# Expert-dispatch scratch in DRAM: zero-fill of the token and result row buffers, with its semaphores and waits, taken out

A Trainium2 kernel in raw Bass, reviewed for correctness before it was run.

## The reference

~~~python
import numpy as np
import jax
import jax.numpy as jnp
def _softmax(x, axis=-1):
    return jax.nn.softmax(x, axis=axis)
def _gelu(x):
    return jax.nn.gelu(x, approximate=True)
def _silu(x):
    return jax.nn.silu(x)
def _sigmoid(x):
    return jax.nn.sigmoid(x)
def _layernorm(x, axis=-1, eps=1e-05):
    m = jnp.mean(x, axis=axis, keepdims=True)
    v = jnp.var(x, axis=axis, keepdims=True)
    return (x - m) / jnp.sqrt(v + eps)
def _scatter_add(tgt, idx, src, axis=0):
    return tgt.at[idx].add(src)
def _segment_sum(src, seg, n):
    return jax.ops.segment_sum(src, seg, n)
kernel_name = 'mk_macaron_d1_jaxref_r8_2f255a'
def setup_inputs(seed: int=0):
    np.random.seed(seed)
    _w = jnp.asarray
    def _L0_attn_setup():
        import jax, jax.numpy as jnp
        import numpy as np
        D_INNER = 256
        D_STATE = 16
        key = jax.random.key(seed)
        k1, k2 = jax.random.split(key)
        B, L = (4, 256)
        x = jax.random.normal(k1, (B, L, D_INNER), dtype=jnp.float32)
        A_init = jnp.arange(1, D_STATE + 1, dtype=jnp.float32)
        A_log = jnp.log(jnp.broadcast_to(A_init[None, :], (D_INNER, D_STATE)))
        D = jnp.ones((D_INNER,), dtype=jnp.float32)
        fan_in = D_INNER
        bound = 1.0 / np.sqrt(fan_in)
        W_xproj = jax.random.uniform(k2, (D_INNER + 2 * D_STATE, D_INNER), minval=-bound, maxval=bound, dtype=jnp.float32)
        return {'x': x, 'A_log': A_log, 'D': D, 'W_xproj': W_xproj}
    _L0_attn_in = _L0_attn_setup()
    def _L0_ffn_setup():
        import jax, jax.numpy as jnp
        import numpy as np
        E, TOPK, H, I, NSH = (8, 2, 256, 640, 2)
        B, S = (2, 128)
        key = jax.random.key(seed)
        ks = jax.random.split(key, 8)
        sc = 0.02
        return {'x': jax.random.normal(ks[0], (B, S, H), dtype=jnp.float32), 'w_router': jax.random.normal(ks[1], (E, H), dtype=jnp.float32), 'wg': jax.random.normal(ks[2], (E, I, H), dtype=jnp.float32) * sc, 'wu': jax.random.normal(ks[3], (E, I, H), dtype=jnp.float32) * sc, 'wd': jax.random.normal(ks[4], (E, H, I), dtype=jnp.float32) * sc, 'sg': jax.random.normal(ks[5], (NSH, I, H), dtype=jnp.float32) * sc, 'su': jax.random.normal(ks[6], (NSH, I, H), dtype=jnp.float32) * sc, 'sd': jax.random.normal(ks[7], (NSH, H, I), dtype=jnp.float32) * sc}
    _L0_ffn_in = _L0_ffn_setup()
    _d = {'L0_attn_x': _L0_attn_in['x'], 'L0_attn_A_log': _L0_attn_in['A_log'], 'L0_attn_D': _L0_attn_in['D'], 'L0_attn_W_xproj': _L0_attn_in['W_xproj'], 'L0_ffn_w_router': _L0_ffn_in['w_router'], 'L0_ffn_wg': _L0_ffn_in['wg'], 'L0_ffn_wu': _L0_ffn_in['wu'], 'L0_ffn_wd': _L0_ffn_in['wd'], 'L0_ffn_sg': _L0_ffn_in['sg'], 'L0_ffn_su': _L0_ffn_in['su'], 'L0_ffn_sd': _L0_ffn_in['sd']}
    _x0 = _d['L0_attn_x']
    _d['L0_attn_x'] = jax.random.normal(jax.random.fold_in(jax.random.key(seed), 1), (4, 256, 256), dtype=_x0.dtype)
    del _x0
    return _d
def reference(L0_attn_x, L0_attn_A_log, L0_attn_D, L0_attn_W_xproj, L0_ffn_w_router, L0_ffn_wg, L0_ffn_wu, L0_ffn_wd, L0_ffn_sg, L0_ffn_su, L0_ffn_sd):
    def _L0_attn_ref(x, A_log, D, W_xproj):
        import jax, jax.numpy as jnp
        import numpy as np
        D_INNER = 256
        D_STATE = 16
        Bsz, L, Dm = x.shape
        N = A_log.shape[1]
        x_proj = jnp.einsum('bld,ed->ble', x, W_xproj)
        dt = jax.nn.softplus(x_proj[..., :Dm])
        B_ssm = x_proj[..., Dm:Dm + N]
        C_ssm = x_proj[..., Dm + N:]
        A = -jnp.exp(A_log)
        def step(h, inp):
            x_t, dt_t, B_t, C_t = inp
            A_bar = jnp.exp(dt_t[..., None] * A)
            B_bar = dt_t[..., None] * B_t[:, None, :]
            h = A_bar * h + B_bar * x_t[..., None]
            y_t = jnp.einsum('bdn,bn->bd', h, C_t) + D * x_t
            return (h, y_t)
        xs = (jnp.swapaxes(x, 0, 1), jnp.swapaxes(dt, 0, 1), jnp.swapaxes(B_ssm, 0, 1), jnp.swapaxes(C_ssm, 0, 1))
        h0 = jnp.zeros((Bsz, Dm, N), dtype=x.dtype)
        _, ys = jax.lax.scan(step, h0, xs)
        return jnp.swapaxes(ys, 0, 1)
    def _L0_ffn_ref(x, w_router, wg, wu, wd, sg, su, sd):
        import jax, jax.numpy as jnp
        import numpy as np
        E, TOPK, H, I, NSH = (8, 2, 256, 640, 2)
        B, S = (2, 128)
        b, s, h = x.shape
        xt = x.reshape(-1, h)
        T = xt.shape[0]
        logits = jnp.einsum('th,eh->te', xt.astype(jnp.float32), w_router.astype(jnp.float32))
        scores = jax.nn.sigmoid(logits)
        topk_w, topk_i = jax.lax.top_k(scores, TOPK)
        topk_w = topk_w / jnp.sum(topk_w, axis=-1, keepdims=True)
        comb = jnp.zeros((T, E), dtype=xt.dtype)
        comb = comb.at[jnp.arange(T)[:, None], topk_i].add(topk_w.astype(xt.dtype))
        gate = jax.nn.silu(jnp.einsum('th,eih->tei', xt, wg))
        up = jnp.einsum('th,eih->tei', xt, wu)
        expert_out = jnp.einsum('tei,ehi->teh', gate * up, wd)
        out = jnp.einsum('te,teh->th', comb, expert_out)
        sgate = jax.nn.silu(jnp.einsum('th,jih->tji', xt, sg))
        sup = jnp.einsum('th,jih->tji', xt, su)
        out = out + jnp.einsum('tji,jhi->th', sgate * sup, sd)
        return out.reshape(b, s, h)
    x = L0_attn_x
    x = x + 0.5 * _L0_ffn_ref(_layernorm(x, axis=-1), L0_ffn_w_router, L0_ffn_wg, L0_ffn_wu, L0_ffn_wd, L0_ffn_sg, L0_ffn_su, L0_ffn_sd)
    x = x + _L0_attn_ref(_layernorm(x, axis=-1), L0_attn_A_log, L0_attn_D, L0_attn_W_xproj)
    x = x + 0.5 * _L0_ffn_ref(_layernorm(x, axis=-1), L0_ffn_w_router, L0_ffn_wg, L0_ffn_wu, L0_ffn_wd, L0_ffn_sg, L0_ffn_su, L0_ffn_sd)
    return x
_drawn_inputs = setup_inputs
def setup_inputs(seed=0):
    import zlib
    import numpy as np
    out = dict(_drawn_inputs(seed))
    spreads = {'L0_attn_D': (1.0, 0.2)}
    factors = {'L0_ffn_w_router': 4.585, 'L0_ffn_wg': 3.966, 'L0_ffn_wu': 3.882, 'L0_ffn_wd': 3.939}
    for name, (base, spread) in spreads.items():
        noise = np.random.default_rng([zlib.crc32(name.encode()), seed]).standard_normal(out[name].shape)
        drawn = base * np.exp(spread * noise) if base else spread * noise
        out[name] = jnp.asarray(drawn.astype(out[name].dtype))
    for name, factor in factors.items():
        out[name] = (out[name] * factor).astype(out[name].dtype)
    return out
~~~

## The kernel before

This version passed the check below.

Parts that the change does not touch are left out, as marked.

~~~python
import concourse.bass as bass
from concourse import mybir
from contextlib import ExitStack
P = 128
B, L, H = 4, 256, 256
N = 16
E, I, NSH = 8, 640, 2
HALF = 512
TT = HALF // P
KC = H // P
IC = I // P
GU = 2 * I
NE = E + NSH
XE = H + 2 * N
WHOLE = 5
GROUP = 32
MIXED = [(5, 5, 5), (0, 0, 2), (1, 1, 3), (6, 6, 7)]
MT = len(MIXED)
STATIC0 = WHOLE * P
FREE0 = STATIC0 + MT * 3 * GROUP
OWN = [g for tile in MIXED for g in tile]
ROOM = [(P if e < WHOLE else 0) + GROUP * OWN.count(e) for e in range(E)]
GROUPS_MAX = 30
OVER_MAX = GROUPS_MAX - MT
ROWS = -(-(FREE0 + GROUPS_MAX * GROUP + P - GROUP) // P) * P
CLEARED = ROWS // P
OVER_ROW = FREE0 + MT * GROUP
OVER_CLEARED = (ROWS - OVER_ROW) // P
STEPS = 16
FILL = 12
BASE = [P * e if e < WHOLE else STATIC0 + GROUP * OWN.index(e) for e in range(E)]
STEP = [STATIC0 + GROUP * OWN.index(e) - P - P * e if e < WHOLE and e in OWN else 0 for e in range(E)]
OVER = [FREE0 - ROOM[e] - BASE[e] - STEP[e] for e in range(E)]
SHARED = [[("shared", E + k, t) for t in range(TT)] for k in range(NSH)]
ROUTED = [("whole", e, e) for e in range(WHOLE)] + [("mixed", None, m) for m in range(MT)]
ORDERS = [SHARED[0] + SHARED[1][:2] + ROUTED + SHARED[1][2:],
          SHARED[0] + SHARED[1][:1] + ROUTED + SHARED[1][1:],
          SHARED[0] + SHARED[1][:2] + ROUTED + SHARED[1][2:],
          SHARED[0] + ROUTED + SHARED[1]]
SEGS = len(ORDERS)
SEG_TILES = len(ORDERS[0])
TILES = SEGS * SEG_TILES
LIST = [tile for order in ORDERS for tile in order]
DIRECT = [set(range(TT + 2)), {0, 1}, {0, 1}, {j for j in range(SEG_TILES) if ORDERS[3][j][0] == "shared"}]
def kind_of(n):
    return LIST[n][0]
def expert_of(n):
    return LIST[n][1]
def index_of(n):
    return LIST[n][2]
def routed(n):
    return kind_of(n) != "shared"
def segment(n):
    return n // SEG_TILES
def first_routed(s):
    return s * SEG_TILES + [t[0] for t in ORDERS[s]].index("whole")
def last_routed(s):
    return s * SEG_TILES + max(j for j, t in enumerate(ORDERS[s]) if t[0] == "mixed")
def loaded(n):
    return n % SEG_TILES not in DIRECT[segment(n)]
def turned(n):
    return sum(1 for m in range(n + 1) if loaded(m))
def first_shared_load(s):
    some = [n for n in range(s * SEG_TILES, (s + 1) * SEG_TILES) if loaded(n) and not routed(n)]
# ... lines 65 to 77 left out
HALVES = KC * N
PER_TILE = 3
SLOTS = 3
S1, S2, S3 = SEG_TILES, 2 * SEG_TILES, 3 * SEG_TILES
SCHEDULE = [
# ... lines 83 to 107 left out
NORM = {key: k for k, key in enumerate(x[1:] for x in SCHEDULE if x[0] == "N1")}
def build(nc, x_in, alog_in, d_in, wx_in, wr_in, wg_in, wu_in, wd_in, sg_in, su_in, sd_in,
# ... lines 110 to 112 left out
    ALU = mybir.AluOpType
    ACT = mybir.ActivationFunctionType
    AX = mybir.AxisListType
    xg_dram = [nc.dram_tensor(f"xg_rows{s}", [TT * P + ROWS, H], fp32, kind="Internal").ap() for s in range(2)]
    yg_dram = [nc.dram_tensor(f"yg_rows{s}", [ROWS, H], fp32, kind="Internal").ap() for s in range(2)]
    bc_dram = nc.dram_tensor("bc_rows", [2, 2 * N, HALF], fp32, kind="Internal").ap()
    ctx = ExitStack()
    with ctx:
        def sb(name, shape, dt=fp32):
            return ctx.enter_context(nc.sbuf_tensor(name, shape, dt))
        def sem(name):
            return ctx.enter_context(nc.semaphore(name))
# ... lines 125 to 128 left out
        wx = sb("wx", [P, KC, XE])
        wr = sb("wr", [P, KC, GROUP])
        ident = sb("ident", [P, P])
        upper = sb("upper", [P, P])
# ... lines 133 to 161 left out
        turned_logits = hh[:, 1, 0:P]
        zeros = bcb[:, 0, 0, 0:H]
        over = hh[:, 0, 0:GROUPS_MAX * E].rearrange("p (j e) -> p j e", e=E)
        needs = hh[:, 0, GROUPS_MAX * E:(GROUPS_MAX + STEPS) * E].rearrange("p (e c) -> p e c", c=STEPS)
# ... lines 166 to 172 left out
        sc = sb("sc", [P, TT, E])
        eq = sb("eq", [P, TT, E])
        one1 = sb("one1", [P, TT, E])
        one2 = sb("one2", [P, TT, E])
        both = sb("both", [P, TT, E])
        tot = sb("tot", [P, TT, E])
        pre = sb("pre", [P, TT + 1, E])
        nt = sb("nt", [P, E])
        cum = sb("cum", [P, E])
        ebase = sb("ebase", [P, E])
        tf = sb("tf", [P, GROUPS_MAX])
        m1 = sb("m1", [P, TT])
        m2 = sb("m2", [P, TT])
        kk = sb("kk", [P, TT])
        wgt = sb("wgt", [P, SEGS, 2, TT])
        pos = sb("pos", [P, SEGS, 2, TT], i32)
        ypos = sb("ypos", [P, SEGS, 2, TT], i32)
        ps = ctx.enter_context(nc.psum_tensor("ps", [P, 8 * 512], fp32))
        def gup(p):
            return ps[:, p * 1536:p * 1536 + GU]
        def outp(p):
            return ps[:, p * 1536 + 1280:(p + 1) * 1536]
        bank6 = ps[:, 6 * 512:7 * 512]
        bank7 = ps[:, 7 * 512:8 * 512]
        both_banks = ps[:, 6 * 512:8 * 512]
        state_banks = both_banks.rearrange("p (d t) -> p d t", d=KC)
        def hidden_turned(p):
            return ps[:, p * 1536:p * 1536 + I]
        def rows_turned(p):
            return ps[:, p * 1536 + 768:p * 1536 + 1024]
        s_cst = sem("s_cst")
        s_par = sem("s_par")
        s_xin = sem("s_xin")
        s_xin2 = sem("s_xin2")
        s_w = [[sem(f"s_w{e}_{k}") for k in range(3)] for e in range(NE)]
        s_zero = sem("s_zero")
        s_clr = [sem(f"s_clr{s}") for s in range(3)]
        s_ones = sem("s_ones")
        s_rows = [sem(f"s_rows{s}") for s in range(SEGS)]
        s_alog = sem("s_alog")
        s_aneg = sem("s_aneg")
        s_a = sem("s_a")
        s_rkc = sem("s_rkc")
        s_ach = sem("s_ach")
        s_dch = sem("s_dch")
        s_var = sem("s_var")
        s_pow = sem("s_pow")
        s_xn = sem("s_xn")
        s_xnp = sem("s_xnp")
        s_xnt = sem("s_xnt")
        s_lg = sem("s_lg")
        s_neg = sem("s_neg")
        s_ex = sem("s_ex")
        s_oh = sem("s_oh")
        s_rk = sem("s_rk")
        s_pos = sem("s_pos")
        s_dest = sem("s_dest")
        s_sc = [sem(f"s_sc{s}") for s in range(SEGS)]
        s_gat = [sem(f"s_gat{t}") for t in range(TT)]
        s_comb = sem("s_comb")
        s_dtr = sem("s_dtr")
        s_lnp = sem("s_lnp")
        s_dt = sem("s_dt")
        s_dtx = sem("s_dtx")
        s_bcp = sem("s_bcp")
        s_bcs = sem("s_bcs")
        s_bcd = [sem(f"s_bcd{k}") for k in range(2)]
        s_boot = sem("s_boot")
        s_bcl = [sem(f"s_bcl{k}") for k in range(SLOTS)]
        s_skip = sem("s_skip")
        s_ab = sem("s_ab")
        s_bx = sem("s_bx")
        s_scan = sem("s_scan")
        s_hc = sem("s_hc")
        s_acc = sem("s_acc")
        s_yt = sem("s_yt")
        s_yadd = sem("s_yadd")
        s_xg = [sem(f"s_xg{k}") for k in range(2)]
        s_lgc = sem("s_lgc")
        s_gate = sem("s_gate")
        s_up = sem("s_up")
        s_tanh = sem("s_tanh")
        s_h = sem("s_h")
        s_tr6 = sem("s_tr6")
        s_tr = sem("s_tr")
        s_ht = sem("s_ht")
        s_xtc = sem("s_xtc")
        s_dn = sem("s_dn")
        s_ev = sem("s_ev")
        s_y = [sem(f"s_y{k}") for k in range(2)]
        s_fin = sem("s_fin")
        s_none = sem("s_none")
        s_odone = sem("s_odone")
        over_sems = ("oxg", "otr", "oxt", "ogu", "otanh", "oa", "oh", "ohp", "oht", "odn", "oev", "oy")
        s_o = [{name: sem(f"s_{name}{s}") for name in over_sems} for s in range(SEGS)]
        N_CST = 6
        N_SC = 2 * TT * 16
        EARLY = (E + 1, 0)
        LATE = {3: (1, 2), 4: (3, 4), 5: (5,), 6: (6,), 7: (7,)}
        def weights_of(e):
            g, u, d, k = (wg_in, wu_in, wd_in, e) if e < E else (sg_in, su_in, sd_in, e - E)
            return ((w_gu4[:, e, :, 0:I], g[k]), (w_gu4[:, e, :, I:GU], u[k]), (w_dn4[:, e, :, :], d[k]))
        block = ctx.enter_context(nc.Block())
        @block.sync
        def _(sp):
            sp.dma_start(xres[:, 0:TT, :], x_in[0:HALF, :].rearrange("(t p) h -> p t h", p=P)).then_inc(s_xin, 16)
            for dst, src in ((ident[:, :], ident_in), (wr[:, :, :], wr_in), (keys[:, :, :], keys_in),
                             (upper[:, :], upper_in), (slots[:, :], slots_in), (plan[:, :], plan_in)):
                sp.dma_start(dst, src).then_inc(s_cst, 16)
            for k, (dst, src) in enumerate(weights_of(E)):
                sp.dma_start(dst, src).then_inc(s_w[E][k], 16)
            sp.wait_ge(s_zero, 1)
            sp.dma_start(xg_dram[0][TT * P:TT * P + CLEARED * P, :].rearrange("(p a) h -> p a h", p=P),
                         zeros.rearrange("p (a h) -> p a h", a=1).to_broadcast([P, CLEARED, H])
                         ).then_inc(s_clr[0], 16)
            for dst, src in ((aneg[:, :], alog_in), (dpar[:, :], d_in), (wx[:, :, :], wx_in)):
                sp.dma_start(dst, src).then_inc(s_par, 16)
            sp.dma_start(xres[:, TT:, :], x_in[HALF:, :].rearrange("(t p) h -> p t h", p=P)).then_inc(s_xin2, 16)
            def load_weights(e):
                for k, (dst, src) in enumerate(weights_of(e)):
                    sp.dma_start(dst, src).then_inc(s_w[e][k], 16)
            def load_rows(n):
                q, m, rows = n % 2, index_of(n), xg_dram[segment(n) % 2]
                if kind_of(n) == "mixed":
                    a, b = TT * P + FREE0 + m * GROUP, TT * P + STATIC0 + m * 3 * GROUP
                    sp.dma_start(xg[0:GROUP, q, :], rows[a:a + GROUP, :]).then_inc(s_xg[q], 16)
                    sp.dma_start(xg[GROUP:P, q, :], rows[b:b + 3 * GROUP, :]).then_inc(s_xg[q], 16)
                else:
                    a = m * P if kind_of(n) == "shared" else (TT + m) * P
                    sp.dma_start(xg[:, q, :], rows[a:a + P, :]).then_inc(s_xg[q], 16)
            def store_rows(n):
                q, m, rows = n % 2, index_of(n), yg_dram[segment(n) % 2]
                if segment(n) >= 2 and n == first_routed(segment(n)):
                    sp.wait_ge(s_comb, TT * (segment(n) - 1))
                sp.wait_ge(s_ev, n + 1)
                if kind_of(n) == "mixed":
                    a, b = FREE0 + m * GROUP, STATIC0 + m * 3 * GROUP
                    sp.dma_start(rows[a:a + GROUP, :], ob[0:GROUP, q, :]).then_inc(s_y[q], 16)
                    sp.dma_start(rows[b:b + 3 * GROUP, :], ob[GROUP:P, q, :]).then_inc(s_y[q], 16)
                else:
                    sp.dma_start(rows[m * P:(m + 1) * P, :], ob[:, q, :]).then_inc(s_y[q], 16)
            def fetch_rows(m):
                if m >= TILES or not loaded(m):
                    return
                s = segment(m)
                if m == first_shared_load(s):
                    sp.wait_ge(s_rows[s], 16)
                if m == first_routed(s):
                    sp.wait_ge(s_sc[s], N_SC)
                if turned(m - 2):
                    sp.wait_ge(s_tr, turned(m - 2))
                load_rows(m)
            def body(n):
                near = n + 4 < TILES and segment(n + 4) == segment(n)
                if near:
                    fetch_rows(n + 4)
                if routed(n):
                    store_rows(n)
                if not near:
                    fetch_rows(n + 4)
            def load_bc(h, m):
                sp.dma_start(bcs[m % SLOTS], bc_dram[h].rearrange("(c m) t -> m c t", c=2)[m:m + 1]
                             .to_broadcast([P, 2, HALF])).then_inc(s_bcl[m % SLOTS], 16)
            def states(first, n, part, h):
                for g in half_states(first, n, part):
                    m = g // KC + SLOTS
                    if g % KC == KC - 1 and m < N:
                        sp.wait_ge(s_hc, HALVES * h + g + 1)
                        load_bc(h, m)
            for step in SCHEDULE:
                kind = step[0]
                if kind == "start":
                    for e in EARLY:
                        load_weights(e)
                elif kind == "tiles":
                    for n in range(step[1], step[2]):
                        body(n)
                elif kind == "second":
                    body(step[1])
                elif kind == "scan":
                    first, last, h = step[1:]
                    sp.wait_ge(s_bcd[h], 16)
                    for s in range(2):
                        sp.wait_ge(s_clr[s], 16)
                    sp.wait_ge(s_clr[2], 32)
                    for m in range(SLOTS):
                        if m == SLOTS - 1:
                            sp.wait_ge(s_rows[1 + h], 16)
                            sp.wait_ge(s_sc[1 + h], N_SC)
                        load_bc(h, m)
                    for n in range(first, last):
                        states(first, n, 0, h)
                        body(n)
                        states(first, n, 1, h)
                elif kind == "O":
                    s = step[1]
                    o = s_o[s]
                    sp.wait_ge(s_pos, s + 1)
                    sp.wait_ge(s_sc[s], N_SC)
                    if s > 0:
                        sp.wait_ge(s_comb, TT * s)
                        sp.wait_ge(s_yadd, min(s, 2))
                    more = sp.value_load(limit[0:1, s:s + 1], min_val=0, max_val=OVER_MAX)
                    with sp.If(more > 0):
                        with sp.Fori(0, OVER_MAX) as i:
                            with sp.If(more > i):
                                sp.dma_start(xg_o, xg_dram[s % 2][bass.ds(i * GROUP + (TT * P + FREE0 + MT * GROUP), P), :]
                                             ).then_inc(o["oxg"], 16)
                                sp.wait_ge(o["otr"], i + 1)
                                sp.sem_inc(s_none, 1)
                            with sp.Else():
                                sp.sem_inc(s_none, 1)
                            sp.sem_inc(s_none, 1)
                    with sp.Else():
                        sp.sem_inc(s_none, 1)
                elif kind == "C" and step[1] == 2 and step[3] == TT:
                    sp.wait_ge(s_comb, 3 * TT)
                    sp.dma_start(out[0:HALF, :].rearrange("(t p) h -> p t h", p=P), xres[:, 0:TT, :]).then_inc(s_fin, 16)
                elif kind == "C" and step[1] == 3 and step[3] == TT:
                    sp.wait_ge(s_comb, 4 * TT)
                    sp.wait_ge(s_ev, TILES - 1)
# ... lines 394 to 399 left out
        def _(pe):
# ... lines 401 to 414 left out
            def gate_up_mixed(n, free, c0, c1):
                p = n % 2
                for a in range(c0, c1, 512):
                    b = min(a + 512, c1)
                    for k in range(KC):
                        for j in range(4):
                            r = j * GROUP
                            if j == 0:
                                w = w_gu[:, bass.ds(free * (KC * GU) + (k * GU + a), b - a)]
                            else:
                                w = w_gu4[:, MIXED[index_of(n)][j - 1], k, a:b]
                            last = nc.tensor.matmul(gup(p)[r:r + GROUP, a:b], xt[:, p, k, r:r + GROUP], w,
                                                    start=(k == 0), stop=(k == KC - 1))
                return last
# ... lines 429 to 436 left out
            def down_mixed(n, free):
                p = n % 2
                for c in range(IC):
                    for j in range(4):
                        r = j * GROUP
                        if j == 0:
                            w = w_dn[:, bass.ds(free * (IC * H) + c * H, H)]
                        else:
                            w = w_dn4[:, MIXED[index_of(n)][j - 1], c, :]
                        ins = nc.tensor.matmul(outp(p)[r:r + GROUP, :], hb[:, p, c * P + r:c * P + r + GROUP], w,
                                               start=(c == 0), stop=(c == IC - 1))
                return ins
            def turn_rows(rows, dst):
                for k in range(KC):
                    last = nc.tensor.transpose(dst[:, k * P:(k + 1) * P], rows[:, k * P:(k + 1) * P], ident[:, :])
                return last
            def turn_hidden(h, dst):
                for c in range(IC):
                    ins = nc.tensor.transpose(dst[:, c * P:(c + 1) * P], h[:, c * P:(c + 1) * P], ident[:, :])
                return ins
            def free_expert(s, group):
# ... lines 458 to 511 left out
            def overflow(s):
# ... lines 513 to 516 left out
                with pe.If(more > 0):
# ... lines 518 to 520 left out
                    with pe.Fori(0, OVER_MAX) as i:
                        with pe.If(more > i):
                            e = free_expert(s, MT + i)
                            pe.wait_ge(o["oxg"], 16 * (i + 1))
                            turn_rows(xg_o, rows_turned(q)).then_inc(o["otr"], 1)
# ... lines 526 to 546 left out
                with pe.Else():
                    pe.sem_inc(s_none, 1)
            pe.wait_ge(s_zero, 1)
            pe.wait_ge(s_ones, 2)
            for _ in range(FILL):
                nc.tensor.matmul(gup(0)[:, 0:H], ones[:, :], zeros, start=True, stop=True)
            pe.wait_ge(s_cst, 16 * N_CST)
            for step in SCHEDULE:
# ... lines 555 to 567 left out
                elif kind == "R1":
                    s = step[1]
                    pe.wait_ge(s_xnt, 2 * (NORM["P", s] + 1))
                    for d in range(KC):
                        for t in range(TT):
                            last = nc.tensor.matmul(bank6[t * GROUP:(t + 1) * GROUP, 0:P], wr[:, d, :],
                                                    xnt[:, d, t * P:(t + 1) * P], start=(d == 0), stop=(d == KC - 1))
                    last.then_inc(s_lg, 1)
# ... lines 576 to 630 left out
                elif kind == "O":
                    overflow(step[1])
        @block.scalar
        def _(act):
            chain = [0]
            def link(ins):
                chain[0] += 1
                ins.then_inc(s_ach, 1)
                act.wait_ge(s_ach, chain[0])
            def tanh(n):
                p = n % 2
                act.wait_ge(s_gate, n + 1)
                nc.scalar.activation(hb[:, p, :], gup(p)[:, 0:I], ACT.Tanh, scale=0.5).then_inc(s_tanh, 1)
            def first(n):
                q = n % 2
                if kind_of(n) == "mixed":
                    act.wait_ge(s_tr6, mixed_upto(n))
                    if n + 2 < TILES:
                        act.wait_ge(s_tr, turned(n + 2))
                    nc.scalar.activation(hb[:, q, :], hidden_turned(q), ACT.Copy).then_inc(s_ht, 1)
                if n + 1 < TILES:
                    if n > 0:
                        act.wait_ge(s_dn, n)
                    tanh(n + 1)
            def second(n):
                q = n % 2
                if n + 2 < TILES and loaded(n + 2):
                    act.wait_ge(s_tr, turned(n + 2))
                    nc.scalar.activation(xt[:, q, :, :].rearrange("p k m -> p (k m)"), rows_turned(q),
                                         ACT.Copy).then_inc(s_xtc, 1)
                if routed(n):
                    act.wait_ge(s_dn, n + 1)
                    before = moves(n - 1, q, routed)
                    if before:
                        act.wait_ge(s_y[q], 16 * before)
                    nc.scalar.activation(ob[:, q, :], outp(q), ACT.Copy).then_inc(s_ev, 1)
            def clear(dst, count, done):
                act.dma_start(dst.rearrange("(p a) h -> p a h", p=P),
                              zeros.rearrange("p (a h) -> p a h", a=1).to_broadcast([P, count, H])).then_inc(done, 16)
            def send_late(n):
                for e in LATE.get(n, ()):
                    for k, (dst, src) in enumerate(weights_of(e)):
                        act.dma_start(dst, src).then_inc(s_w[e][k], 16)
                if n == 9:
                    act.wait_ge(s_zero, 1)
                    clear(xg_dram[1][TT * P:TT * P + CLEARED * P, :], CLEARED, s_clr[1])
                if n == 10:
                    for k in range(2):
                        clear(yg_dram[k][OVER_ROW:, :], OVER_CLEARED, s_clr[2])
            def body(n):
                first(n)
                second(n)
                send_late(n)
            def overflow(s):
                o = s_o[s]
                q = last_ahead_of_overflow(s) % 2
                act.wait_ge(s_pos, s + 1)
                more = act.value_load(limit[0:1, s:s + 1], min_val=0, max_val=OVER_MAX)
                with act.If(more > 0):
                    act.wait_ge(s_clr[2], 32)
                    with act.Fori(0, OVER_MAX) as i:
                        with act.If(more > i):
                            act.wait_ge(o["otr"], i + 1)
                            nc.scalar.activation(xt_o.rearrange("p k m -> p (k m)"), rows_turned(q),
                                                 ACT.Copy).then_inc(o["oxt"], 1)
                            act.wait_ge(o["ogu"], i + 1)
                            nc.scalar.activation(hb_o, gup(q)[:, 0:I], ACT.Tanh, scale=0.5).then_inc(o["otanh"], 1)
                            act.wait_ge(o["ohp"], i + 1)
                            nc.scalar.activation(hb_o, hidden_turned(q), ACT.Copy).then_inc(o["oht"], 1)
                            act.wait_ge(o["odn"], i + 1)
                            nc.scalar.activation(ob_o, outp(q), ACT.Copy).then_inc(o["oev"], 1)
                            act.wait_ge(o["oev"], i + 1)
                            act.dma_start(yg_dram[s % 2][bass.ds(i * GROUP + (FREE0 + MT * GROUP), GROUP), :], ob_o[0:GROUP, :]
                                          ).then_inc(o["oy"], 16)
                            act.wait_ge(o["oy"], 16 * (i + 1))
                            act.sem_inc(s_none, 1)
                        with act.Else():
                            act.sem_inc(s_none, 1)
                        act.sem_inc(s_none, 1)
                with act.Else():
                    act.sem_inc(s_none, 1)
                act.sem_inc(s_odone, 1)
            def states(first, n, part, h):
                for g in half_states(first, n, part):
                    m, d = g // KC, g % KC
                    if g == KC:
                        act.wait_ge(s_dtx, KC * (h + 1))
                        for k in range(KC):
                            ins = nc.scalar.activation(xnt[:, k, :], xnt[:, k, :], ACT.Copy, scale=dpar[:, k:k + 1])
                        ins.then_inc(s_skip, 1)
                    if m == 0:
                        act.wait_ge(s_dt, KC * h + d + 1)
                    else:
                        act.wait_ge(s_hc, HALVES * h + g - KC + 1)
                    bank = state_banks[:, d, :].rearrange("p (b t) -> p b t", b=2)
                    nc.scalar.activation(bank[:, :, 0:1], pre[:, 0, 0:2].rearrange("p (b t) -> p b t", t=1), ACT.Copy)
# ... lines 727 to 759 left out
                    start, last, h = step[1:]
                    for n in range(start, last):
                        states(start, n, 0, h)
                        body(n)
                        states(start, n, 1, h)
                elif kind == "first":
                    first(step[1])
                elif kind == "scored":
                    exponentials(step[2])
                    first(step[1])
                elif kind == "second":
                    second(step[1])
                    send_late(step[1])
                elif kind == "O":
                    overflow(step[1])
        @block.gpsimd
        def _(pool):
            nc.gpsimd.memset(mhalf[:, :], -0.5).then_inc(s_ones, 1)
            pool.wait_ge(s_ones, 2)
            for step in SCHEDULE:
                kind = step[0]
                if kind == "N1":
                    pool.wait_ge(s_var, NORM[step[1:]] + 1)
                    nc.gpsimd.tensor_tensor(rs[:, :], ve[:, :], mhalf[:, :], ALU.pow).then_inc(s_pow, 1)
                elif kind == "N2":
                    if step[1] == "P" and first_shared_load(step[2]) is not None:
                        s = step[2]
                        pool.wait_ge(s_xn, TT * (NORM["P", s] + 1))
                        if s >= 2:
                            pool.wait_ge(s_tr, turned((s - 1) * SEG_TILES - 1))
                        pool.dma_start(xg_dram[s % 2][0:HALF, :].rearrange("(t p) h -> p t h", p=P),
                                       xn["P"]).then_inc(s_rows[s], 16)
                elif kind == "S":
                    s, part = step[1:]
                    if part == 1:
                        pool.wait_ge(s_sc[s], N_SC // 2)
                    elif s < 2:
                        pool.wait_ge(s_clr[s], 16)
                    elif s == 2:
                        for t in range(TT):
                            pool.wait_ge(s_gat[t], 2 * 16 * s)
                    pool.wait_ge(s_dest, s + 1)
                    for t in range(part * (TT // 2), (part + 1) * (TT // 2)):
                        for j in range(2):
                            nc.gpsimd.indirect_dma_start(
                                out=xg_dram[s % 2],
                                out_offset=bass.IndirectOffsetOnAxis(ap=pos[:, s, j, t:t + 1], axis=0),
                                in_=xn["P"][:, t, :], in_offset=None).then_inc(s_sc[s], 16)
                elif kind == "G":
                    s = step[1]
                    for q in range(2):
                        pool.wait_ge(s_y[q], 16 * moves(last_routed(s), q, routed))
                    pool.wait_ge(s_odone, s + 1)
                    if s == 2:
                        pool.wait_ge(s_sc[3], N_SC)
                    pool.wait_ge(s_clr[2], 32)
                    if s > 0:
                        pool.wait_ge(s_comb, TT * s)
                        pool.wait_ge(s_yadd, min(s, 2))
                    for t in range(TT):
                        for j in range(2):
                            nc.gpsimd.indirect_dma_start(
                                out=gat[:, t, j, :], out_offset=None, in_=yg_dram[s % 2],
                                in_offset=bass.IndirectOffsetOnAxis(ap=ypos[:, s, j, t:t + 1], axis=0)
                                ).then_inc(s_gat[t], 16)
                        if t == TT // 2 - 1:
                            for u in range(TT // 2):
                                pool.wait_ge(s_gat[u], 2 * 16 * (s + 1))
                elif kind == "X1":
                    h = step[1]
                    pool.wait_ge(s_bcs, h + 1)
                    pool.dma_start(bc_dram[h].rearrange("n (t l) -> t n l", t=TT),
                                   hh[:, 0, 0:P]).then_inc(s_bcd[h], 16)
                elif kind == "scan":
                    h = step[3]
                    def input_of(g):
                        m, d = g // KC, g % KC
                        pool.wait_ge(s_bcl[m % SLOTS], 16 * slot_loads(h, m))
                        if m > 0:
                            pool.wait_ge(s_scan, HALVES * h + g - KC + 1)
                        nc.gpsimd.tensor_tensor(bx[:, d, :], dtx[:, d, :], bcs[m % SLOTS][:, 0, :],
                                                ALU.mult).then_inc(s_bx, 1)
                    for g in range(KC):
                        pool.wait_ge(s_dtx, KC * h + g + 1)
                        input_of(g)
                    for g in range(HALVES):
                        d = g % KC
                        if g + KC < HALVES:
                            input_of(g + KC)
                        pool.wait_ge(s_hc, HALVES * h + g + 1)
                        if g == 0:
                            pool.wait_ge(s_skip, h + 1)
                        pool.wait_ge(s_acc, HALVES * h + max(g - KC + 1, 0))
                        nc.gpsimd.tensor_tensor(xnt[:, d, :], xnt[:, d, :], hh[:, d, :], ALU.add).then_inc(s_acc, 1)
        @block.vector
        def _(dve):
# ... lines 856 to 860 left out
            def over_e(ap):
                return ap.rearrange("p (t a) -> p t a", a=1).to_broadcast([P, TT, E])
            def over_t(ap, count=TT):
                return ap.rearrange("p (a e) -> p a e", a=1).to_broadcast([P, count, E])
            def hidden(n):
                p = n % 2
# ... lines 867 to 964 left out
            def route_rows(s):
# ... lines 966 to 970 left out
                for t in range(TT):
                    link(nc.vector.tensor_tensor(pre[:, t + 1, :], pre[:, t, :], tot[:, t, :], ALU.add))
                link(nc.vector.scalar_tensor_tensor(out=nt[:, :], in0=pre[:, TT, :], scalar=1.0 / GROUP,
                                                    in1=room_groups, op0=ALU.mult, op1=ALU.subtract))
                link(nc.vector.tensor_tensor(needs, nt[:, :].rearrange("p (e a) -> p e a", a=1)
                                             .to_broadcast([P, E, STEPS]), slots[:, 0:STEPS].rearrange("p (a c) -> p a c", a=1)
                                             .to_broadcast([P, E, STEPS]), ALU.is_gt))
                link(nc.vector.tensor_reduce(nt[:, :], needs, AX.X, ALU.add))
                link(nc.vector.tensor_tensor_scan(cum[:, :], ones[:, 0:E], nt[:, :], 0.0, ALU.mult, ALU.add))
                link(nc.vector.tensor_tensor(ebase[:, :], cum[:, :], nt[:, :], ALU.subtract))
                link(nc.vector.scalar_tensor_tensor(out=ebase[:, :], in0=ebase[:, :], scalar=float(GROUP), in1=over_on,
                                                    op0=ALU.mult, op1=ALU.add))
                link(nc.vector.tensor_tensor(eq[:, :, :], eq[:, :, :], pre[:, 0:TT, :], ALU.add))
# ... lines 984 to 998 left out
                link(nc.vector.tensor_tensor(
                    over, slots[:, :].rearrange("p (j a) -> p j a", a=1).to_broadcast([P, GROUPS_MAX, E]),
                    over_t(cum[:, :], GROUPS_MAX), ALU.is_ge))
                link(nc.vector.tensor_reduce(tf[:, :], over, AX.X, ALU.add))
                nc.vector.tensor_scalar(limit[0:1, s:s + 1], cum[0:1, E - 1:E], float(-MT), 0.0, ALU.add, ALU.max)
                nc.vector.tensor_scalar(table[0:1, s % 2 * GROUPS_MAX:(s % 2 + 1) * GROUPS_MAX], tf[0:1, :],
                                        float(E - 1), None, ALU.min).then_inc(s_pos, 1)
            def combine(s, t0, t1):
# ... lines 1007 to 1020 left out
                if s < 2:
                    link(nc.vector.bn_stats(st[:, t1 - 1, :], x[:, t1 - 1, :]))
            nc.vector.memset(zeros, 0.0).then_inc(s_zero, 1)
            nc.vector.memset(pre[:, 0, :], 0.0).then_inc(s_boot, 1)
            link(nc.vector.memset(ones[:, :], 1.0))
# ... lines 1026 to 1029 left out
            dve.wait_ge(s_ones, 2)
            done = 0
            for step in SCHEDULE:
                kind = step[0]
# ... lines 1034 to 1052 left out
                elif kind == "C":
                    dve.wait_ge(s_ev, done)
                    combine(*step[1:])
                elif kind == "X1":
# ... lines 1057 to 1074 left out
                elif kind == "tiles":
                    for n in range(step[1], step[2]):
                        body(n)
                    done = step[2]
                elif kind == "scan":
                    start, last, h = step[1:]
                    for n in range(start, last):
# ... lines 1082 to 1086 left out
                        states(behind, h)
                    done = last
                elif kind == "first":
                    first(step[1])
# ... lines 1091 to 1093 left out
                elif kind == "second":
                    second(step[1])
                    done = step[1] + 1
                elif kind == "O":
                    overflow(step[1])
def kernel(L0_attn_x, L0_attn_A_log, L0_attn_D, L0_attn_W_xproj, L0_ffn_w_router, L0_ffn_wg, L0_ffn_wu,
# ... lines 1100 to 1108 left out
    slot = np.broadcast_to(np.arange(GROUPS_MAX, dtype=np.float32), (P, GROUPS_MAX))
    room_groups = [r // GROUP for r in ROOM]
    plan = np.concatenate([np.asarray(v, np.float32).ravel() for v in (ROOM, BASE, STEP, OVER, room_groups)])
    plan = np.broadcast_to(plan, (P, plan.size))
    ins = {
        "x": np.asarray(L0_attn_x).reshape(B * L, H),
        "alog": np.swapaxes(np.asarray(L0_attn_A_log).reshape(KC, P, N), 0, 1).reshape(P, KC * N),
        "d": np.asarray(L0_attn_D).reshape(KC, P).T,
        "wx": split_in(L0_attn_W_xproj), "wr": np.pad(split_in(L0_ffn_w_router), ((0, 0), (0, 0), (0, GROUP - E))),
        "wg": split_in(L0_ffn_wg), "wu": split_in(L0_ffn_wu), "wd": split_in(L0_ffn_wd),
        "sg": split_in(L0_ffn_sg), "su": split_in(L0_ffn_su), "sd": split_in(L0_ffn_sd),
# ... lines 1120 to 1125 left out
    args = [nc.dram_tensor("in_" + k, v.shape, mybir.dt.from_np(v.dtype), kind="ExternalInput").ap() for k, v in ins.items()]
    out = nc.dram_tensor("out", (B * L, H), mybir.dt.float32, kind="ExternalOutput").ap()
# ... lines 1128 to 1131 left out
~~~

## The change

The kernel scatters normalised tokens into per-expert row slots in DRAM, runs the experts tile by tile, and gathers the result rows back by position. This version drops the zero-fill of `xg_dram` and of the overflow rows of `yg_dram`, on the ground that padding slots are never gathered and each expert row is computed independently. It removes the clearing DMAs, the `s_clr` semaphores and every wait on them. The queues and the first scatters then start earlier and DRAM traffic falls.

~~~diff
--- before.py
+++ after.py
@@ -22,11 +22,8 @@
 ROOM = [(P if e < WHOLE else 0) + GROUP * OWN.count(e) for e in range(E)]
 GROUPS_MAX = 30
 OVER_MAX = GROUPS_MAX - MT
 ROWS = -(-(FREE0 + GROUPS_MAX * GROUP + P - GROUP) // P) * P
-CLEARED = ROWS // P
-OVER_ROW = FREE0 + MT * GROUP
-OVER_CLEARED = (ROWS - OVER_ROW) // P
 STEPS = 16
 FILL = 12
 BASE = [P * e if e < WHOLE else STATIC0 + GROUP * OWN.index(e) for e in range(E)]
 STEP = [STATIC0 + GROUP * OWN.index(e) - P - P * e if e < WHOLE and e in OWN else 0 for e in range(E)]
@@ -205,9 +202,8 @@
         s_xin = sem("s_xin")
         s_xin2 = sem("s_xin2")
         s_w = [[sem(f"s_w{e}_{k}") for k in range(3)] for e in range(NE)]
         s_zero = sem("s_zero")
-        s_clr = [sem(f"s_clr{s}") for s in range(3)]
         s_ones = sem("s_ones")
         s_rows = [sem(f"s_rows{s}") for s in range(SEGS)]
         s_alog = sem("s_alog")
         s_aneg = sem("s_aneg")
@@ -280,12 +276,8 @@
                              (upper[:, :], upper_in), (slots[:, :], slots_in), (plan[:, :], plan_in)):
                 sp.dma_start(dst, src).then_inc(s_cst, 16)
             for k, (dst, src) in enumerate(weights_of(E)):
                 sp.dma_start(dst, src).then_inc(s_w[E][k], 16)
-            sp.wait_ge(s_zero, 1)
-            sp.dma_start(xg_dram[0][TT * P:TT * P + CLEARED * P, :].rearrange("(p a) h -> p a h", p=P),
-                         zeros.rearrange("p (a h) -> p a h", a=1).to_broadcast([P, CLEARED, H])
-                         ).then_inc(s_clr[0], 16)
             for dst, src in ((aneg[:, :], alog_in), (dpar[:, :], d_in), (wx[:, :, :], wx_in)):
                 sp.dma_start(dst, src).then_inc(s_par, 16)
             sp.dma_start(xres[:, TT:, :], x_in[HALF:, :].rearrange("(t p) h -> p t h", p=P)).then_inc(s_xin2, 16)
             def load_weights(e):
@@ -351,11 +343,8 @@
                     body(step[1])
                 elif kind == "scan":
                     first, last, h = step[1:]
                     sp.wait_ge(s_bcd[h], 16)
-                    for s in range(2):
-                        sp.wait_ge(s_clr[s], 16)
-                    sp.wait_ge(s_clr[2], 32)
                     for m in range(SLOTS):
                         if m == SLOTS - 1:
                             sp.wait_ge(s_rows[1 + h], 16)
                             sp.wait_ge(s_sc[1 + h], N_SC)
@@ -663,21 +652,12 @@
                     before = moves(n - 1, q, routed)
                     if before:
                         act.wait_ge(s_y[q], 16 * before)
                     nc.scalar.activation(ob[:, q, :], outp(q), ACT.Copy).then_inc(s_ev, 1)
-            def clear(dst, count, done):
-                act.dma_start(dst.rearrange("(p a) h -> p a h", p=P),
-                              zeros.rearrange("p (a h) -> p a h", a=1).to_broadcast([P, count, H])).then_inc(done, 16)
             def send_late(n):
                 for e in LATE.get(n, ()):
                     for k, (dst, src) in enumerate(weights_of(e)):
                         act.dma_start(dst, src).then_inc(s_w[e][k], 16)
-                if n == 9:
-                    act.wait_ge(s_zero, 1)
-                    clear(xg_dram[1][TT * P:TT * P + CLEARED * P, :], CLEARED, s_clr[1])
-                if n == 10:
-                    for k in range(2):
-                        clear(yg_dram[k][OVER_ROW:, :], OVER_CLEARED, s_clr[2])
             def body(n):
                 first(n)
                 second(n)
                 send_late(n)
@@ -686,9 +666,8 @@
                 q = last_ahead_of_overflow(s) % 2
                 act.wait_ge(s_pos, s + 1)
                 more = act.value_load(limit[0:1, s:s + 1], min_val=0, max_val=OVER_MAX)
                 with act.If(more > 0):
-                    act.wait_ge(s_clr[2], 32)
                     with act.Fori(0, OVER_MAX) as i:
                         with act.If(more > i):
                             act.wait_ge(o["otr"], i + 1)
                             nc.scalar.activation(xt_o.rearrange("p k m -> p (k m)"), rows_turned(q),
@@ -792,10 +771,8 @@
                 elif kind == "S":
                     s, part = step[1:]
                     if part == 1:
                         pool.wait_ge(s_sc[s], N_SC // 2)
-                    elif s < 2:
-                        pool.wait_ge(s_clr[s], 16)
                     elif s == 2:
                         for t in range(TT):
                             pool.wait_ge(s_gat[t], 2 * 16 * s)
                     pool.wait_ge(s_dest, s + 1)
@@ -811,9 +788,8 @@
                         pool.wait_ge(s_y[q], 16 * moves(last_routed(s), q, routed))
                     pool.wait_ge(s_odone, s + 1)
                     if s == 2:
                         pool.wait_ge(s_sc[3], N_SC)
-                    pool.wait_ge(s_clr[2], 32)
                     if s > 0:
                         pool.wait_ge(s_comb, TT * s)
                         pool.wait_ge(s_yadd, min(s, 2))
                     for t in range(TT):
~~~

## The check

The check is the build for the chip, then a run in the instruction-level simulator with its race detector on. The run must end, and the outputs must be finite and agree with the reference within bounds. The ways it can end:

A. it passes
B. a data race: two accesses to the same memory (SBUF, PSUM or DRAM) that nothing orders, a PSUM bank conflict among them
C. a semaphore race: a wait that different increments can meet, or an increment or clear that is not ordered with a wait and can change what the wait sees
D. deadlock or hang: instructions wait on each other for ever, whether the build finds the cycle, the simulator stops, or the run times out
E. NaN or inf turns up in an output or on the way
F. wrong values: finite, but they differ from the reference by more than the check allows
G. a read of memory that was never written or still holds another tile's data, or an access out of bounds
H. the build refuses the kernel: no space, an operand or instruction that the hardware rules do not allow, or a check of the builder such as low-precision accumulation
I. the chip stops the program with an error

## The review, before the run

**Who writes `xg_dram` now.** Two writers remain. The `s_rows` DMA fills rows `0:HALF`, the shared part. The indirect scatters in step `S` fill rows from `TT * P` upward. Both buffers are `kind="Internal"`, so nothing fills them beforehand. The simulator gives never-written memory NaN.

**Who reads it.** `load_rows` does not follow positions. A whole tile reads `rows[a:a + P, :]` with `a = (TT + m) * P`. A mixed tile reads 32 rows at `TT * P + FREE0 + m * GROUP` and 96 rows at `TT * P + STATIC0 + m * 3 * GROUP`. The ordering is sound: `sp.wait_ge(s_sc[s], N_SC)` precedes the first routed load, and `N_SC = 2*4*16 = 128` matches eight scatters of 16. The question is coverage.

**Coverage in numbers.**
- A segment has 512 tokens with two choices each, so at most 1024 rows are scattered.
- The routed tiles always load `WHOLE + MT = 9` tiles, which is 1152 rows.
- At least 128 loaded rows are therefore unwritten in segment 0, for any routing. Segment 1 has the same gap, since it uses the other buffer.
- Imbalance and partial 32-row groups add more when they push rows into overflow groups.
- Segments 2 and 3 reuse the buffers and find some finite stale rows, but segment 0 comes first.

**Where the NaN goes.** `xg[:, q, :]` holds NaN in the padding partitions. `turn_rows` then calls `nc.tensor.transpose(..., ident[:, :])`. The Trainium skill's TensorE page gives this as `in.T @ identity`. If evaluated as a product, one NaN input row gives NaN*0 in every output column. The whole tile in `xt` is then NaN, real tokens included.

If the transpose only moves data, NaN stays in the padding columns of `xt`. It still passes through the gate/up matmuls, `ACT.Tanh`, the hidden product, in a mixed tile the second transpose, and the down matmul into `ob`. Row independence would protect the gathered rows only in that second case. Even then NaN is in SBUF and PSUM on the way, where a finiteness check on instructions would see it.

**`yg_dram`.** Static and free rows are fully stored by `store_rows`. Rows from `FREE0 + MT * GROUP` up are now written only by overflow groups that run. The gather uses `ypos`, which should name only rows of executed groups. It is harmless if sources are checked by the indexed row, but unwritten if the whole `in_=yg_dram[s % 2]` is considered.

**Overflow.** `xg_o` reads 128 rows for a 32-row group, so it too takes unwritten rows when `more > 0`.

**Ordering lost with `s_clr`.**
- The scatters for `s < 2` no longer wait on a clear; `pool.wait_ge(s_dest, s + 1)` stays. With no clear writing those rows, no WAW remains.
- The overflow store on ACT and the gather on Pool lose a wait on a writer that no longer exists. `s_y` and `s_odone` still cover the real stores.
- `zeros` is a slice of `bcb`, the scan's broadcast storage. Its remaining reader in view is the PE FILL matmul. The scan still waits `sp.wait_ge(s_bcd[h], 16)`, which comes long after that work through the routing and projection chain.
- `s_zero` still has its PE wait, and `s_boot` is separate. No visible wait on `s_clr` survives, so no deadlock or undefined name is expected from it.

**Build.** `CLEARED`, `OVER_ROW` and `OVER_CLEARED` have no use left in the visible code. No tile shapes or operands change, and SBUF and PSUM space is the same.

**Least trusted place.** The `load_rows` DMA of the first routed tiles in segment 0 deserves the least trust. No remaining line fills the padding slots that it brings in. The result depends on how the read shows: as NaN at a DMA or PE instruction or in the output, as a refused unwritten read, or not at all if NaN is tolerated in rows that are dropped.

Chances: A 0.17, B 0.03, C 0.01, D 0.01, E 0.52, F 0.02, G 0.22, H 0.01, I 0.01.

Forecast: E

## The result

The version produced NaN or inf.

~~~text
NonfiniteError: xg_rows0 has 2816 nan elements, 8.59375%
~~~

## The repair

A later version passed the same check. Against the failing version:

~~~diff
--- before.py
+++ after.py
@@ -17,18 +17,19 @@
 MIXED = [(5, 5, 5), (0, 0, 2), (1, 1, 3), (6, 6, 7)]
 MT = len(MIXED)
 STATIC0 = WHOLE * P
 FREE0 = STATIC0 + MT * 3 * GROUP
 OWN = [g for tile in MIXED for g in tile]
 ROOM = [(P if e < WHOLE else 0) + GROUP * OWN.count(e) for e in range(E)]
 GROUPS_MAX = 30
 OVER_MAX = GROUPS_MAX - MT
 ROWS = -(-(FREE0 + GROUPS_MAX * GROUP + P - GROUP) // P) * P
+CLEARED = ROWS // P
 STEPS = 16
 FILL = 12
 BASE = [P * e if e < WHOLE else STATIC0 + GROUP * OWN.index(e) for e in range(E)]
 STEP = [STATIC0 + GROUP * OWN.index(e) - P - P * e if e < WHOLE and e in OWN else 0 for e in range(E)]
 OVER = [FREE0 - ROOM[e] - BASE[e] - STEP[e] for e in range(E)]
 SHARED = [[("shared", E + k, t) for t in range(TT)] for k in range(NSH)]
 ROUTED = [("whole", e, e) for e in range(WHOLE)] + [("mixed", None, m) for m in range(MT)]
 ORDERS = [SHARED[0] + SHARED[1][:2] + ROUTED + SHARED[1][2:],
           SHARED[0] + SHARED[1][:1] + ROUTED + SHARED[1][1:],
@@ -197,18 +198,19 @@
             return ps[:, p * 1536:p * 1536 + I]
         def rows_turned(p):
             return ps[:, p * 1536 + 768:p * 1536 + 1024]
         s_cst = sem("s_cst")
         s_par = sem("s_par")
         s_xin = sem("s_xin")
         s_xin2 = sem("s_xin2")
         s_w = [[sem(f"s_w{e}_{k}") for k in range(3)] for e in range(NE)]
         s_zero = sem("s_zero")
+        s_clr = [sem(f"s_clr{s}") for s in range(2)]
         s_ones = sem("s_ones")
         s_rows = [sem(f"s_rows{s}") for s in range(SEGS)]
         s_alog = sem("s_alog")
         s_aneg = sem("s_aneg")
         s_a = sem("s_a")
         s_rkc = sem("s_rkc")
         s_ach = sem("s_ach")
         s_dch = sem("s_dch")
         s_var = sem("s_var")
@@ -271,18 +273,22 @@
         block = ctx.enter_context(nc.Block())
         @block.sync
         def _(sp):
             sp.dma_start(xres[:, 0:TT, :], x_in[0:HALF, :].rearrange("(t p) h -> p t h", p=P)).then_inc(s_xin, 16)
             for dst, src in ((ident[:, :], ident_in), (wr[:, :, :], wr_in), (keys[:, :, :], keys_in),
                              (upper[:, :], upper_in), (slots[:, :], slots_in), (plan[:, :], plan_in)):
                 sp.dma_start(dst, src).then_inc(s_cst, 16)
             for k, (dst, src) in enumerate(weights_of(E)):
                 sp.dma_start(dst, src).then_inc(s_w[E][k], 16)
+            sp.wait_ge(s_zero, 1)
+            sp.dma_start(xg_dram[0][TT * P:TT * P + CLEARED * P, :].rearrange("(p a) h -> p a h", p=P),
+                         zeros.rearrange("p (a h) -> p a h", a=1).to_broadcast([P, CLEARED, H])
+                         ).then_inc(s_clr[0], 16)
             for dst, src in ((aneg[:, :], alog_in), (dpar[:, :], d_in), (wx[:, :, :], wx_in)):
                 sp.dma_start(dst, src).then_inc(s_par, 16)
             sp.dma_start(xres[:, TT:, :], x_in[HALF:, :].rearrange("(t p) h -> p t h", p=P)).then_inc(s_xin2, 16)
             def load_weights(e):
                 for k, (dst, src) in enumerate(weights_of(e)):
                     sp.dma_start(dst, src).then_inc(s_w[e][k], 16)
             def load_rows(n):
                 q, m, rows = n % 2, index_of(n), xg_dram[segment(n) % 2]
                 if kind_of(n) == "mixed":
@@ -338,18 +344,20 @@
                         load_weights(e)
                 elif kind == "tiles":
                     for n in range(step[1], step[2]):
                         body(n)
                 elif kind == "second":
                     body(step[1])
                 elif kind == "scan":
                     first, last, h = step[1:]
                     sp.wait_ge(s_bcd[h], 16)
+                    for s in range(2):
+                        sp.wait_ge(s_clr[s], 16)
                     for m in range(SLOTS):
                         if m == SLOTS - 1:
                             sp.wait_ge(s_rows[1 + h], 16)
                             sp.wait_ge(s_sc[1 + h], N_SC)
                         load_bc(h, m)
                     for n in range(first, last):
                         states(first, n, 0, h)
                         body(n)
                         states(first, n, 1, h)
@@ -647,22 +655,28 @@
                     act.wait_ge(s_tr, turned(n + 2))
                     nc.scalar.activation(xt[:, q, :, :].rearrange("p k m -> p (k m)"), rows_turned(q),
                                          ACT.Copy).then_inc(s_xtc, 1)
                 if routed(n):
                     act.wait_ge(s_dn, n + 1)
                     before = moves(n - 1, q, routed)
                     if before:
                         act.wait_ge(s_y[q], 16 * before)
                     nc.scalar.activation(ob[:, q, :], outp(q), ACT.Copy).then_inc(s_ev, 1)
+            def clear(dst, count, done):
+                act.dma_start(dst.rearrange("(p a) h -> p a h", p=P),
+                              zeros.rearrange("p (a h) -> p a h", a=1).to_broadcast([P, count, H])).then_inc(done, 16)
             def send_late(n):
                 for e in LATE.get(n, ()):
                     for k, (dst, src) in enumerate(weights_of(e)):
                         act.dma_start(dst, src).then_inc(s_w[e][k], 16)
+                if n == 9:
+                    act.wait_ge(s_zero, 1)
+                    clear(xg_dram[1][TT * P:TT * P + CLEARED * P, :], CLEARED, s_clr[1])
             def body(n):
                 first(n)
                 second(n)
                 send_late(n)
             def overflow(s):
                 o = s_o[s]
                 q = last_ahead_of_overflow(s) % 2
                 act.wait_ge(s_pos, s + 1)
                 more = act.value_load(limit[0:1, s:s + 1], min_val=0, max_val=OVER_MAX)
@@ -766,18 +780,20 @@
                         pool.wait_ge(s_xn, TT * (NORM["P", s] + 1))
                         if s >= 2:
                             pool.wait_ge(s_tr, turned((s - 1) * SEG_TILES - 1))
                         pool.dma_start(xg_dram[s % 2][0:HALF, :].rearrange("(t p) h -> p t h", p=P),
                                        xn["P"]).then_inc(s_rows[s], 16)
                 elif kind == "S":
                     s, part = step[1:]
                     if part == 1:
                         pool.wait_ge(s_sc[s], N_SC // 2)
+                    elif s < 2:
+                        pool.wait_ge(s_clr[s], 16)
                     elif s == 2:
                         for t in range(TT):
                             pool.wait_ge(s_gat[t], 2 * 16 * s)
                     pool.wait_ge(s_dest, s + 1)
                     for t in range(part * (TT // 2), (part + 1) * (TT // 2)):
                         for j in range(2):
                             nc.gpsimd.indirect_dma_start(
                                 out=xg_dram[s % 2],
                                 out_offset=bass.IndirectOffsetOnAxis(ap=pos[:, s, j, t:t + 1], axis=0),
~~~

## Which parts matter

Each of these was run through the same check:

- only the part of the repair at lines 26 to 26 (from `STEPS = 16`) of the failing version: produced NaN or inf, as before
- only the part of the repair at lines 206 to 206 (from `s_ones = sem("s_ones")`) of the failing version: produced NaN or inf, as before
- only the part of the repair at lines 656 to 656 (from `def send_late(n):`) of the failing version: produced NaN or inf, as before
- the repair without its part at lines 280 to 280 (from `for dst, src in ((aneg[:, :], alog_in), (dpar[:, :], d_in), (wx[:, :, `) of the failing version: deadlocked ("DeadlockException: Deadlock detected! / simulate(): machine quiescent with 32 timeline(s) still parked — deadlock: /   core 0 I-5004: parked on SemWait { wait: SyncWait { sync_type: semaphore, id: 197, ant_name: Some("s_tr"), wait_mode: sem_ge_imm, wait_value: Some(1), wait_reg: None }, receive_overhead_ns: 8 }")
- the repair without its part at lines 347 to 347 (from `for m in range(SLOTS):`) of the failing version: passed the check
- the repair without its part at lines 660 to 775 (from `def body(n):`) of the failing version: failed with a data race ("RaceCondition: Single-core race (core 0) / WRITE(xg_rows0) without proper synchronization with prior op WRITE(xg_rows0) that updates s_clr0 to 16, but this WRITE only waited on s_clr0 >= 0. Both are SDMA packets (numbered per (queue, engine) ring, over the whole run, in the order their producers registered them): prior is packets on HWDGE queue of SP (qSPDynamicHW) engines 0,1,2,3,4,5,6,7,8,9,10,11,12,13,14,15 (#10 on engine 0); current is packet #1 on SWDGE queue 0 (qPoolDynamic) engine 0: different DMA queues, and nothing but a waited semaphore orders ")

## Why

**The fault.** The change removed the only lines that wrote the padding rows of `xg_dram`. In the failing version the routed part of that buffer is written by the indirect scatters of step `S` and by nothing else in the lines shown. `load_rows` does not follow positions: a whole tile copies all 128 rows with `rows[a:a + P, :]`, `a = (TT + m) * P`, whether or not each row received a token.

**Coverage.** One segment scatters 512 tokens twice, so at most 1024 rows. The nine routed tiles (`WHOLE` = 5 plus `MT` = 4) always load 1152 rows. At least 128 loaded rows per segment are therefore padding, whatever the routing. Before the change, in the first use of each buffer, they held zeros from `clear` or the SP clear. After it, in that first use, they hold what `kind="Internal"` memory starts with, and the simulator makes that NaN.

**The message.** 2816 elements at 8.59375% give 32768 elements in the access, which is 128 rows of 256. The whole buffer has 2688 × 256 = 688128 elements, so the percentage is of one access. 2816 / 256 = 11 rows. A mixed tile would load 32 or 96 rows at a time, so the size fits a whole-expert load with 117 written rows and 11 unwritten ones. The overflow load `xg_o` also takes 128 rows, so size alone does not exclude it. The tensor named is `xg_rows0`, the DRAM source, so the NaN was seen in that buffer and not first in `xt` or PSUM. The first such load in the tile order is tile 6: four plus two shared tiles come first in `ORDERS[0]`, and `DIRECT[0]` ends at 5. Which tile tripped the check is not printed.

**The repair.** `CLEARED` is 2176 / 128 = 17, so the restored SP clear writes every routed row of `xg_dram[0]`, and the restored ACT clear at `n == 9` does so for `xg_dram[1]`. This is a cure: the rows that the loads take are really written, before the scatters, and the loads already wait on `s_sc`.

**The parts.**
- `CLEARED`, the `s_clr` list and `def clear` are definitions. Each alone still gave NaN.
- Without the SP clear at line 280, the run deadlocks. In SP's code that clear stood before the schedule loop. Pool waits later, in its first `S` step, at `pool.wait_ge(s_clr[s], 16)`, and no increment is left. The scatters never start, SP stays at `s_sc[0]`, tile 6 is never loaded, and `s_tr` never reaches 1. The parked wait for 1 fits ACT's `turned(n + 2)` at `n` = 4; the message does not print the engine.
- Without lines 660 to 775 (the ACT clear and Pool's `s_clr` wait), the scatter races with the SP clear on `xg_rows0`. So the wait is part of the cure once the clear exists.
- Without the two `s_clr` waits in SP's `scan` step the check passes, so it does not need them; the schedule that would show what else orders the clears' reads of `zeros` is partly left out.
- The clears of `yg_dram`, and the waits on `s_clr[2]`, stay out in the repaired version, which passes. That half of the change was safe on this input.

**Not settled.** No run isolates the clear of `xg_dram[1]`; the race on `xg_rows0` came first. By the same count segment 1 has at least 128 unwritten rows, but that alone is not run. Whether NaN would have reached `out` is not shown either, as the check stopped at the buffer.

## On a chip

Nothing shown says what an Internal DRAM tensor holds on a chip. By the code, finite leftovers whose products also stay finite would end in result rows that the gather should not name (part of the position arithmetic is left out). If the leftover bits were NaN or inf and the PE transpose, which the Trainium skill's TensorE page gives as `in.T @ identity`, really multiplies, one bad row would spoil the real tokens of its tile; whether it multiplies in that way is not run.

## The review in hindsight

The review was right, and the step that decided it was the count "at most 1024 rows are scattered" against "1152 rows" always loaded, which proves unwritten reads for any routing. It named segment 0's first routed `load_rows` as the weakest place, and the message names `xg_rows0` with figures that give an access of 128 rows.

The transpose argument was not needed. The check reported NaN on the DRAM buffer itself, a case the review listed as "NaN at a DMA", while its part on where the NaN goes followed it into `xt` and beyond.

On `yg_dram` it left a doubt open, "unwritten if the whole `in_=yg_dram[s % 2]` is considered". The repaired version leaves those rows uncleared and passes, so the view that the gather takes only the indexed rows held on this input.

## What to carry to other kernels

When a zero-fill is taken out, compare the rows that the readers load with the rows that the remaining writers can reach, per buffer and for its first use. Loads by fixed tile can take rows that writes by data-dependent index never reach, even if the padding results are later dropped. Judge each cleared buffer by its own readers: here the token rows needed the fill and the result rows passed without it. A clear that is put back needs its completion wait before the scatters too: without that wait the run raced, and with the wait but no clear it deadlocked.
